# A change to a kernel

A Trainium2 kernel in raw Bass. Each change is traced through the code before it is run; then its result is given, and at the end why.

## The inputs

From the reference program:

~~~python
kernel_name = 'mk_adj_resnorm_d2_adj_r2_97d3ad'
~~~

The reference program's inputs, by name, type and shape:

~~~text
x: float32 [4096, 128]
adj: float32 [4096, 4096]
L0_gnn_W_proj: float32 [128, 128]
L0_gnn_b_proj: float32 [128]
L0_gnn_W_gcn: float32 [128, 128]
L0_gnn_b_gcn: float32 [128]
L1_gnn_node_weight: float32 [256, 128]
L1_gnn_node_bias: float32 [128]
L1_gnn_edge_weight: float32 [128, 128]
L1_gnn_edge_bias: float32 [128]
~~~

## The kernel

This version passes the check below. Parts that the changes do not touch are left out, as marked.

~~~python
import concourse.bass as bass
from concourse import mybir
from concourse.alu_op_type import AluOpType as ALU
from contextlib import ExitStack
import numpy as np
P = 128
SQ = 32
F = 128
TOP = 350
EPS = 1e-5
MAX8 = 8
RSQRT_SEED = 0x5F3759DF
NEWTON = 3
LN_STEPS = 5 + 3 * NEWTON
def build(nc, x, adj, w_proj, b_proj, w_gcn, b_gcn, node_w, node_b, edge_w, edge_b, out):
    f32, f32r, i32 = mybir.dt.float32, mybir.dt.float32r, mybir.dt.int32
# ... lines 17 to 31 stand in the diff
    SLOTS = 4
    HSLOTS = 4
    HPC = PIECES * HALVES
    SP_QUARTERS = range(QUARTERS // 2)
    ACT_QUARTERS = range(QUARTERS // 2, QUARTERS)
    LAST = (CHUNKS - 1, CHUNKS // 2 - 1, 1)
    SQ_POOL = HB * CH * 5 // 8
    PARTS = [(0, TILES // 2), (TILES // 2, TILES // 2)]
    TOGETHER = 3
    NORMS = 2 * CHUNKS + 1
    EARLY = 3
    ctx = ExitStack()
    with ctx:
# ... lines 45 to 50 left out
        shared_at = -(-nc.sbuf_base // SQ) * SQ
        sb("shared", [P, HSLOTS * HB * CH])
        masks = nc.alloc_sbuf_tensor_at("masks", [P, HSLOTS, HB, CH], f32r, offset=shared_at)
        early = nc.alloc_sbuf_tensor_at("early", [P, 2, N], f32, offset=shared_at)
        a_rows = sb("a_rows", [P, SLOTS, ROWSETS, PCOLS])
        a_cols = sb("a_cols", [P, HSLOTS, HB, CH])
        x_rows = sb("x_rows", [P, BLOCKS, F])
        rhs = sb("rhs", [P, BLOCKS, F])
        x1_hi = sb("x1_hi", [P, BLOCKS, F], f32r)
        x1_lo = sb("x1_lo", [P, BLOCKS, F], f32r)
# ... lines 61 to 65 left out
        y_rows = sb("y_rows", [P, TILES, F])
# ... lines 67 to 71 left out
        diag = sb("diag", [P, BLOCKS])
        ident = sb("ident", [P, P])
        ones = sb("ones", [P, P])
        bn = sb("bn", [P, TILES, 6])
        mean = sb("mean", [P, TILES])
        var = sb("var", [P, TILES])
        root = sb("root", [P, TILES])
        tmp = sb("tmp", [P, TILES])
        signs = sb("signs", [P, CHUNKS * PIECES])
        negs = sb("negs", [P, CHUNKS * PIECES])
        chunk_signs = sb("chunk_signs", [P, CHUNKS])
        over = sb("over", [P, CHUNKS])
# ... lines 84 to 88 left out
        to_rows = pb("to_rows", [P, TILES, F])
        to_cols = pb("to_cols", [P, CH])
        stage = [pb(f"stage{k}", [P, CH]) for k in range(4)]
        acc_m = stage[2:4]
        last_acc = [acc[LAST[2]], stage[0]]
        last_acc_m = [acc_m[LAST[2]], stage[1]]
# ... lines 95 to 111 stand in the diff
        def half_out(hs):
            return a_cols[:, hs, :, :].rearrange("p b (r i) -> p r b i", i=SQ)
        def flat(t, hs):
            return t[:, hs, :, :].rearrange("p b c -> p (b c)")
        def blk(t, b):
# ... lines 117 to 125 stand in the diff
            return t.rearrange("f (m q i) -> f q m i", q=QUARTERS, i=SQ)
        def part_of(cols, at, tiles):
            return cols.rearrange("p (q m i) -> p q m i", q=QUARTERS, i=SQ)[:, :, at:at + tiles, :]\
                .rearrange("p q m i -> p q (m i)")
        feat_t = early[:, 0, :]
# ... lines 131 to 134 left out
        g_small = row(3).rearrange("p (k f) -> p k f", f=F)
        g_pick, g_cols, g_gt, g_lt, g_sum, g_x, g_y = (g_small[:, k, :] for k in range(7))
        g_out = n_rows[:, 0, 0, :]
# ... lines 138 to 147 stand in the diff
        wl1_loaded = sem("wl1_loaded")
        a_loaded = [sem(f"a_loaded{k}") for k in range(SLOTS)]
        zeroed = sem("zeroed")
# ... lines 151 to 156 left out
        turned = [sem("turned_l0"), sem("turned_l1")]
# ... lines 158 to 160 left out
        masked = sem("masked")
        half_used = [sem("half_used_l0"), sem("half_used_l1")]
        signed = sem("signed")
        counted = sem("counted")
# ... lines 165 to 169 left out
        y_ready = sem("y_ready")
        y_step = sem("y_step")
        ln_step = sem("ln_step")
        normed = sem("normed")
        hi_ready = sem("hi_ready")
        lo_ready = sem("lo_ready")
# ... lines 176 to 198 left out
        def chunks(eng, body):
            body((0, 0, 0), None)
            with eng.Fori(0, (CHUNKS - 2) // 2) as pair:
# ... lines 202 to 209 stand in the diff
        turns, hids, rhss = ([(kind, g) for g in range(GROUPS)] for kind in ("turn", "hid", "rhs"))
        USES = turns[:2]
        for k in range(GROUPS):
# ... lines 213 to 215 left out
        HEAD = [stage[0][:], stage[1][:], stage[2][:], stage[3][:], to_cols[:],
                to_rows[:].rearrange("p t f -> p (t f)")]
        def bank_of(n):
            return HEAD[n % len(HEAD)]
        def count_of(kind, g):
            n = USES.index((kind, g))
            return sum(by_dve[:n + 1]) if by_dve[n] else n + 1 - sum(by_dve[:n + 1])
        def emptied(eng, n):
            if by_dve[n]:
                eng.wait_ge(stage_dve, count_of(*USES[n]))
# ... lines 226 to 239 stand in the diff
        block = ctx.enter_context(nc.Block())
        @block.gpsimd
        def _(pool):
# ... lines 243 to 247 left out
            def layer0(chunk, before):
                for h in range(HPC):
                    part = flat(a_cols, h % HSLOTS)[:, 0:SQ_POOL]
                    pool.wait_ge(turned[0], chunk[0] * HPC + h + 1)
                    nc.gpsimd.tensor_tensor(part, part, part, ALU.mult).then_inc(squared_pool, 1)
            chunks(pool, layer0)
        @block.sync
        def _(sp):
# ... lines 256 to 264 stand in the diff
            sp.dma_start(b_col[:, 0:1], b_proj.rearrange("(p a) -> p a", a=1)).then_inc(proj_loaded, 16)
# ... lines 266 to 315 stand in the diff
                        sp.dma_start(diag[:, 0:1], bass.AP(adj.tensor, t * (P * (N + 1)), [[N + 1, P], [1, 1]]))\
                            .then_inc(g_loaded[1], 16)
                    sp.wait_ge(normed, t + NORMS + ALL_TILES + 1)
                    sp.dma_start(out[bass.ds(t * P, P), :], g_out).then_inc(g_stored, 16)
                g_tiles(sp, g_load0)
                g_tiles(sp, g_load1)
                sp.wait_ge(g_stored, 16 * ALL_TILES)
        @block.scalar
        def _(act):
# ... lines 325 to 339 stand in the diff
            for n, (kind, g) in enumerate(USES):
                if by_dve[n]:
                    continue
                act.wait_ge(staged, n + 1)
                if kind == "hid":
# ... lines 345 to 351 stand in the diff
            act.wait_ge(gcn_loaded, 32)
            def relu_out(chunk):
                c, q, parity = chunk
                act.wait_ge(half_used[0], HPC * (c + 1))
# ... lines 356 to 364 stand in the diff
                    if h == 3 and before:
                        relu_out(before)
                    n = c * HPC + h
# ... lines 368 to 374 stand in the diff
                        high_part(before)
                    act.wait_ge(squared_act, n + 1)
                    act.wait_ge(squared_pool, n + 1)
                    nc.scalar.activation(a_cols[:, hs, :, :], a_cols[:, hs, :, :], ACT.Tanh)\
                        .then_inc(tanh_done, 1)
            chunks(act, layer0)
            relu_out(LAST)
            def layer1(chunk, before):
                c = chunk[0]
                for s in range(PIECES):
                    if s == 1 and before:
                        keep_sums(before)
                    if s == 0 and not before:
                        high_part(LAST)
                    piece = a_rows[:, s, :, :]
                    col = c * PIECES + s
                    act.wait_ge(turned[1], c * HPC + HALVES * (s + 1))
                    nc.scalar.activation(piece, piece, ACT.Sign, accum_out=signs[:, bass.ds(col, 1)])\
                        .then_inc(signed, 1)
                    act.wait_ge(signed, col + 1)
                    nc.scalar.activation(piece, piece, ACT.Relu, scale=-1.0,
# ... lines 396 to 402 stand in the diff
                nc.scalar.copy(by_tile(z_t[:]), by_set(acc[parity][:])).then_inc(sums_kept, 1)
            chunks(act, layer1)
            for part, (at, tiles) in enumerate(PARTS):
                act.wait_ge(last_summed, part + 1)
                nc.scalar.copy(by_tile(z_t[:])[:, :, at:at + tiles, :],
# ... lines 408 to 414 stand in the diff
        @block.vector
        def _(dve):
            def turn(layer, c, h):
                s, hs = h // HALVES, h % HSLOTS
                n = c * HPC + h
                if h % HALVES == 0 and not (layer == 1 and is_first(c)):
                    dve.wait_ge(a_loaded[s], 16 * QUARTERS * (c + layer * (CHUNKS - 1) + 1))
                if h >= HSLOTS or not is_first(c):
                    dve.wait_ge(half_used[layer], n + 1 - HSLOTS)
                elif layer == 1:
                    dve.wait_ge(half_used[0], HPC * CHUNKS + n + 1 - HSLOTS)
                nc.vector.transpose(half_out(hs), half_in(s, h % HALVES)).then_inc(turned[layer], 1)
                return n, hs
            for n, (kind, g) in enumerate(USES):
                if not by_dve[n]:
                    continue
                if kind == "rhs" and g in (4, 5, 7):
                    turn(0, 0, (4, 5, 7).index(g))
                dve.wait_ge(staged, n + 1)
                if kind == "turn":
                    nc.vector.tensor_copy(group(feat_t, g), bank_of(n)).then_inc(stage_dve, 1)
                else:
                    nc.vector.tensor_copy(rhs[:, g * TILES:(g + 1) * TILES, :],
                                          bank_of(n).rearrange("p (b f) -> p b f", f=F)).then_inc(stage_dve, 1)
            def norm(base, src, dst, tiles):
# ... lines 440 to 444 left out
                def variance():
# ... lines 446 to 450 left out
                    step(2, nc.vector.tensor_tensor(v, even[:, :, 2], odd[:, :, 2], ALU.add))
                    nc.vector.tensor_scalar(m, m, 0.5, None, ALU.mult)
                    nc.vector.tensor_scalar(v, v, 1.0 / F, EPS, ALU.mult, ALU.add)
                    step(3, nc.vector.scalar_tensor_tensor(out=t, in0=t, scalar=0.25, in1=t, op0=ALU.mult,
                                                           op1=ALU.mult))
                    step(4, nc.vector.tensor_tensor(v, v, t, ALU.add))
                    step(5, nc.vector.tensor_scalar(y.bitcast(i32), v.bitcast(i32), -0.5, float(RSQRT_SEED),
                                                    ALU.mult, ALU.add))
                def newton():
                    for n in range(NEWTON):
                        k = 6 + 3 * n
                        step(k, nc.vector.scalar_tensor_tensor(out=t, in0=y, scalar=-0.5, in1=y, op0=ALU.mult,
                                                               op1=ALU.mult))
                        step(k + 1, nc.vector.tensor_tensor(t, t, v, ALU.mult))
                        step(k + 2, nc.vector.scalar_tensor_tensor(out=y, in0=t, scalar=1.5, in1=y, op0=ALU.add,
                                                                   op1=ALU.mult))
                def scaled():
                    for k in range(tiles):
                        ins = nc.vector.tensor_scalar(dst(k), src(k), mean[:, k:k + 1], root[:, k:k + 1],
                                                      ALU.subtract, ALU.mult)
                    ins.then_inc(normed, 1)
                return variance, newton, scaled
# ... lines 473 to 488 stand in the diff
                    turn(0, chunk[0], h)
                    if h == 4 and before:
                        residual0(before)
                        norm0(before, 0)
                    if h == 5 and before:
                        norm0(before, 1)
                    if h == 6 and before:
                        norm0(before, 2)
                    if h == 7 and before:
                        low_part(before)
                    if chunk is LAST and h == 4:
                        dve.wait_ge(bias_staged, 1)
                        nc.vector.tensor_copy(bias_bc[:], stage[0][:, 0:2 * F].rearrange("p (k f) -> p k f", f=F))\
                            .then_inc(bias_ready, 1)
            chunks(dve, layer0)
            def before_layer1(h):
                if h == 3:
                    residual0(LAST)
                    norm0(LAST, 0)
                    norm0(LAST, 1)
                    norm0(LAST, 2)
                if h == 4:
                    low_part(LAST)
            def keep_sums_m(chunk):
                c, _, parity = chunk
                dve.wait_ge(half_used[1], HPC * (c + 1))
# ... lines 515 to 541 stand in the diff
                dve.wait_ge(last_summed, part + 1)
                nc.vector.tensor_copy(by_tile(sm_t[:])[:, :, at:at + tiles, :],
                                      last_acc_m[part][:, 0:tiles * P]
                                      .rearrange("f (q m i) -> f q m i", q=QUARTERS, i=SQ)).then_inc(sums_m_kept, 1)
            def last_norm(part):
                at, tiles = PARTS[part]
                y = y_rows[:, at:at + tiles, :]
                dve.wait_ge(rows_ready, 2 * CHUNKS + part)
                dve.wait_ge(y_step, CHUNKS)
                nc.vector.tensor_tensor(y, y, last_rows[part], ALU.add).then_inc(y_ready, 1)
                dve.wait_ge(y_ready, 2 * CHUNKS + part)
                if part == 0:
                    dve.wait_ge(stored[LAST[2]], 16 * QUARTERS * LAST[1])
                for step in norm(LN_STEPS * (2 * CHUNKS - 1 + part), lambda k: y[:, k, :],
                                 lambda k: n_rows[:, LAST[2], at + k, :], tiles):
                    step()
            def layer1(chunk, before):
                for h in range(HPC):
# ... lines 560 to 564 left out
                    dve.wait_ge(turned[1], n + 1)
                    nc.vector.tensor_scalar(masks[:, hs, :, :], a_cols[:, hs, :, :], 0.0, None, ALU.is_gt)\
                        .then_inc(masked, 1)
# ... lines 568 to 570 left out
            dve.wait_ge(counted, CHUNKS * PIECES)
# ... lines 572 to 580 left out
            nc.vector.reduce_sum(fails[0:SQ, 0:1], over[0:SQ, :], axis=mybir.AxisListType.X).then_inc(stats_step, 1)
# ... lines 582 to 591 left out
            dve.wait_ge(normed, NORMS)
            dve.wait_ge(stats_step, 6)
            nc.vector.memset(held_at[:], 0.0).then_inc(flag_ready, 1)
            with when_failed(dve):
# ... lines 596 to 599 left out
                def keep_largest(t):
                    base = t * SELECT_STEPS
                    dve.wait_ge(g_loaded[0], t * 32 + 32)
                    nc.vector.scalar_tensor_tensor(out=g_work, in0=g_in, scalar=0.0, in1=g_in, op0=ALU.max,
                                                   op1=ALU.mult).then_inc(g_squared, 1)
                    dve.wait_ge(g_tanh, t + 1)
                    nc.vector.tensor_copy(g_work, g_kept).then_inc(g_select, 1)
                    with dve.Fori(0, ROUNDS) as r:
# ... lines 608 to 620 left out
                    dve.wait_ge(g_select, done + 4)
                    nc.vector.tensor_tensor(g_kept, g_kept, g_work, ALU.subtract).then_inc(g_select, 1)
                    held(g_select, done + 5)
# ... lines 624 to 632 stand in the diff
                        if layer == 1:
                            nc.vector.tensor_scalar(g_gt, stage[0][:, 0:P], 0.0, None, ALU.is_gt)
                            last = nc.vector.tensor_scalar(g_lt, stage[0][:, 0:P], 0.0, None, ALU.is_lt)
                        last.then_inc(g_split, 1)
                        dve.wait_ge(g_product, n + 1)
                        dve.wait_ge(g_added, n + u + 1)
                        nc.vector.tensor_tensor(g_sum, g_sum, stage[1][:, 0:F], ALU.add).then_inc(g_added, 1)
                    dve.wait_ge(g_added, (u + 1) * (BLOCKS + 1))
# ... lines 641 to 647 stand in the diff
                    dve.wait_ge(g_y_step, t * 2 + 1)
                    nc.vector.scalar_tensor_tensor(out=g_y, in0=g_y, scalar=0.0, in1=g_x, op0=ALU.max,
                                                   op1=ALU.add).then_inc(g_y_step, 1)
# ... lines 651 to 657 stand in the diff
                g_tiles(dve, g_layer0)
                with dve.Fori(0, BLOCKS) as b:
                    nc.vector.tensor_copy(g_pick, feat_t[:, bass.ds(b * P, P)]).then_inc(g_w_picked, 1)
                    dve.wait_ge(g_w_product, b + 1)
                    for k, kept in enumerate((g_pos, g_neg, rhs)):
# ... lines 663 to 672 stand in the diff
                    dve.wait_ge(g_y_step, (t + ALL_TILES) * 2 + 1)
                    nc.vector.scalar_tensor_tensor(out=g_y, in0=bias_bc[:, 0, :], scalar=diag[:, 0:1],
                                                   in1=g_y, op0=ALU.mult, op1=ALU.add).then_inc(g_y_step, 1)
                    dve.wait_ge(g_y_step, (t + ALL_TILES) * 2 + 2)
                    g_norm(t + ALL_TILES)
                    held(g_stored, t * 16 + 16)
                    nc.vector.memset(held_at[:, 1:2], 0.0).then_inc(g_tile_free, 1)
                g_tiles(dve, g_layer1)
        @block.tensor
        def _(pe):
            pe.wait_ge(consts, 2)
            for n, (kind, g) in enumerate(USES):
# ... lines 685 to 687 left out
                if kind == "turn":
                    pe.wait_ge(x_loaded[g * TILES // PB], 16 * QUARTERS)
                    for k in range(TILES):
                        last = nc.tensor.transpose(bank[:, k * P:(k + 1) * P], x_rows[:, g * TILES + k, :], ident[:])
                elif kind == "hid":
# ... lines 693 to 695 left out
                    last = nc.tensor.matmul(bank, w_pg[:, 0, :], group(feat_t, g), start=True, stop=True)
                else:
# ... lines 698 to 700 left out
                    for k in range(TILES):
                        last = nc.tensor.matmul(bank[:, k * P:(k + 1) * P], blk(h_t, g * TILES + k),
                                                w_pg[:, 1, :], start=True, stop=True)
                last.then_inc(staged, 1)
            def turn_to_rows(chunk):
                c = chunk[0]
                pe.wait_ge(z_ready, c + 1)
                if not is_first(c):
                    pe.wait_ge(y_ready, c)
                for k in range(TILES):
                    last = nc.tensor.transpose(to_rows[:, k, :], z_t[:, k * P:(k + 1) * P], ident[:])
                last.then_inc(rows_ready, 1)
            def layer0(chunk, before):
                c, q, parity = chunk
                if not isinstance(c, int) or c > 1:
                    pe.wait_ge(z_ready, c - 1)
                for h in range(HPC):
                    n = c * HPC + h
# ... lines 719 to 725 stand in the diff
                            .then_inc(bias_staged, 1)
                    pe.wait_ge(tanh_done, n + 1)
                    for k in range(HB):
                        b = h * HB + k
                        last = nc.tensor.matmul(acc[parity][:], rhs[:, b, :], a_cols[:, h % HSLOTS, k, :],
                                                start=(b == 0), stop=(b == BLOCKS - 1))
                    last.then_inc(half_used[0], 1)
                    if h == 0 and before:
                        turn_to_rows(before)
            chunks(pe, layer0)
            def products(sums, sums_m, b, cols, mask):
                nc.tensor.matmul(sums, x_rows[:, b, :], cols, start=(b == 0), stop=(b == BLOCKS - 1))
                nc.tensor.matmul(sums_m, x1_hi[:, b, :], mask, start=(b == 0), stop=False)
                return nc.tensor.matmul(sums_m, x1_lo[:, b, :], mask, start=False, stop=(b == BLOCKS - 1))
            def block_products(parity, h, k):
                return products(acc[parity][:], acc_m[parity][:], h * HB + k, a_cols[:, h % HSLOTS, k, :],
                                masks[:, h % HSLOTS, k, :])
            def weigh(rows, at, tiles):
                for k in range(tiles):
                    nc.tensor.matmul(rows[:, k, :], blk(z_t, at + k), w_pne[:, 2, :], start=True, stop=False)
                    last = nc.tensor.matmul(rows[:, k, :], blk(sm_t, at + k), w_pne[:, 0, :], start=False, stop=True)
                last.then_inc(rows_ready, 1)
            def chunk_rows(chunk):
                c = chunk[0]
                pe.wait_ge(sums_kept, c + 1)
                pe.wait_ge(sums_m_kept, c + 1)
# ... lines 752 to 778 stand in the diff
                if chunk is LAST:
                    last_chunk(before)
# ... lines 781 to 787 left out
                for h in range(HPC):
                    pe.wait_ge(masked, c * HPC + h + 1)
                    for k in range(HB):
                        last = block_products(parity, h, k)
                    last.then_inc(half_used[1], 1)
                    if h == 0:
                        chunk_rows(before)
            def last_chunk(before):
                apart = HPC - TOGETHER
                def half_products(h, part):
                    at, tiles = PARTS[part]
                    for k in range(HB):
                        last = products(last_acc[part][:, 0:tiles * P], last_acc_m[part][:, 0:tiles * P], h * HB + k,
# ... lines 801 to 803 left out
                def part_rows(part):
                    at, tiles = PARTS[part]
                    pe.wait_ge(sums_kept, CHUNKS + part)
                    pe.wait_ge(sums_m_kept, CHUNKS + part)
                    if part == 0:
                        pe.wait_ge(y_ready, 2 * CHUNKS - 1)
                    weigh(last_rows[part], at, tiles)
                pe.wait_ge(sums_kept, LAST[0] - 1)
                pe.wait_ge(sums_m_kept, LAST[0] - 1)
                for h in range(apart):
                    pe.wait_ge(masked, LAST[0] * HPC + h + 1)
                    half_products(h, 0)
                    half_products(h, 1).then_inc(half_used[1], 1)
                    if h == 0:
                        chunk_rows(before)
                for h in range(apart, HPC):
                    pe.wait_ge(masked, LAST[0] * HPC + h + 1)
                    last = half_products(h, 0)
                last.then_inc(last_summed, 1)
                pe.wait_ge(stats_step, 1)
                for q in range(QUARTERS):
                    last = nc.tensor.matmul(stats_at[0:SQ, 0:CHUNKS], ident[:, q * SQ:(q + 1) * SQ], chunk_signs[:],
                                            start=(q == 0), stop=(q == QUARTERS - 1))
                last.then_inc(stats_pe, 1)
                half_products(apart, 1)
                pe.wait_ge(stats_step, 4)
                nc.tensor.matmul(stats_at[0:1, CHUNKS:CHUNKS + 2], ones[:, 0:1], fails[:], start=True, stop=True)\
                    .then_inc(stats_pe, 1)
                part_rows(0)
                for h in range(apart + 1, HPC):
                    last = half_products(h, 1)
                last.then_inc(last_summed, 1)
                part_rows(1)
            chunks(pe, layer1)
            with when_failed(pe):
                def g_contract(layer, u):
                    with pe.Fori(0, BLOCKS) as b:
                        n = u * BLOCKS + b
                        pe.wait_ge(g_picked, n + 1)
                        nc.tensor.transpose(stage[0][:, 0:P], g_pick, ident[:]).then_inc(g_turned, 1)
                        pe.wait_ge(g_split, n + 1)
                        parts = [(g_cols, rhs)] + [(g_gt, g_pos), (g_lt, g_neg)] * layer
                        for k, (cols, operand) in enumerate(parts):
# ... lines 847 to 853 stand in the diff
                g_tiles(pe, g_layer0)
                with pe.Fori(0, BLOCKS) as b:
# ... lines 856 to 862 stand in the diff
                g_tiles(pe, g_layer1)
_INS = ['x', 'adj', 'L0_gnn_W_proj', 'L0_gnn_b_proj', 'L0_gnn_W_gcn', 'L0_gnn_b_gcn', 'L1_gnn_node_weight',
# ... lines 865 to 879 left out
~~~

## The check

Each version is built for the chip and then run in the instruction-level simulator with its race detector on. The run must end, and the outputs must be finite and agree with the reference within bounds. A version can fail by a data race, a semaphore race, a deadlock, NaN or inf, wrong values, a read of memory that it has not written, or a refusal by the build. The simulator fills memory that was never written with NaN and refuses most reads of bytes that still belong to an earlier tile.

## Change 1, to the kernel above

~~~diff
--- before.py
+++ after.py
@@ -17,15 +17,15 @@
     ACT = mybir.ActivationFunctionType
     N = adj.shape[0]
     QUARTERS = P // SQ
-    QUARTER = N // QUARTERS
+    SPAN = N // 4
     BLOCKS = N // P
     CH = 512
     CHUNKS = N // CH
     ROWSETS = CH // SQ
     TILES = CH // P
     ALL_TILES = N // P
-    PIECES = 4
-    PCOLS = QUARTER // PIECES
+    PIECES = N // SPAN
+    PCOLS = SPAN // QUARTERS
     HALVES = 2
     HB = PCOLS // HALVES // SQ
     PB = HB * HALVES
@@ -95,17 +95,21 @@
         stats_at = acc[1 - LAST[2]]
         last_rows = [to_rows[:, 0:PARTS[0][1], :],
                      to_cols[:, 0:PARTS[1][1] * F].rearrange("p (t f) -> p t f", f=F)]
-        adj_sets = adj.rearrange("(r c i) k -> (c i) r k", c=CHUNKS, i=SQ)
-        x_blocks = x.rearrange("(q b j) f -> q j b f", q=QUARTERS, j=SQ)
-        out_sets = out.rearrange("(q m c i) f -> q (c i) m f", q=QUARTERS, m=TILES, i=SQ)
+        x_blocks = x.rearrange("(s q b j) f -> s q j b f", q=QUARTERS, b=PB, j=SQ)
         def quarter_of(s, q):
             return a_rows[SQ * q:SQ * (q + 1), s, :, :]
-        def quarter_in(c, s, q):
-            return adj_sets[bass.ds(c * SQ, SQ), :, q * QUARTER + s * PCOLS:q * QUARTER + (s + 1) * PCOLS]
+        def quarter_in(rows, s, q):
+            span, half = rows
+            src = adj[bass.ds(span * SPAN, SPAN), s * SPAN + q * PCOLS:s * SPAN + (q + 1) * PCOLS]
+            return src.rearrange("(r h i) k -> h i r k", h=2, i=SQ)[half]
+        def rows_out(rows, q):
+            span, half = rows
+            dst = out[bass.ds(span * SPAN + q * PCOLS, PCOLS), :]
+            return dst.rearrange("(m h i) f -> h i m f", h=2, i=SQ)[half]
         def x_of(g, q):
             return x_rows[SQ * q:SQ * (q + 1), g * PB:(g + 1) * PB, :]
         def x_in(g, q):
-            return x_blocks[q][:, g * PB:(g + 1) * PB, :]
+            return x_blocks[g][q]
         def half_in(slot, h):
             w = PCOLS // HALVES
             return a_rows[:, slot, :, h * w:(h + 1) * w].rearrange("p r (b j) -> p r b j", j=SQ)
@@ -117,9 +121,12 @@
             return t[:, b * P:(b + 1) * P]
         def group(t, g):
             return t[:, g * CH:(g + 1) * CH]
-        def rows_at(t, c):
-            return t[:].rearrange("p (m c) f -> p m c f", c=CHUNKS)[:, :, bass.ds(c, 1), :]\
-                .rearrange("p m o f -> p m (o f)")
+        def rows_at(t, rows):
+            span, half = rows
+            return t[:, bass.ds(span * PB, PB), :].rearrange("p (m h) f -> h p m f", h=2)[half]
+        def diag_at(rows, m):
+            span, half = rows
+            return diag[:, bass.ds(span * PB + 2 * m + half, 1)]
         def by_set(t):
             return t.rearrange("f (q m i) -> f q m i", q=QUARTERS, i=SQ)
         def by_tile(t):
@@ -138,10 +145,10 @@
         g_pos = a_cols[:, 0:2, :, :].rearrange("p s b c -> p (s b c)").rearrange("p (b f) -> p b f", f=F)
         g_neg = a_cols[:, 2:4, :, :].rearrange("p s b c -> p (s b c)").rearrange("p (b f) -> p b f", f=F)
         def g_blk(t):
-            return t.rearrange("p (q b j) -> p b q j", q=QUARTERS, j=SQ)
-        def g_nodes(q, s):
-            t = feat_t.rearrange("f (b q j) -> f q b j", q=QUARTERS, j=SQ)
-            return t[:, q, bass.ds(s * QUARTERS, QUARTERS), :]
+            return t.rearrange("p (s q b j) -> p s b q j", q=QUARTERS, b=PB, j=SQ)
+        def g_nodes(span, q, e):
+            t = feat_t.rearrange("f (s e b q j) -> f s e q b j", e=PB // TILES, b=TILES, q=QUARTERS, j=SQ)
+            return t[:, bass.ds(span, 1), e, bass.ds(q, 1), :, :].rearrange("f a c b j -> f (a c b) j")
         x_loaded = [sem(f"x_loaded{g}") for g in range(PIECES)]
         proj_loaded = sem("proj_loaded")
         gcn_loaded = sem("gcn_loaded")
@@ -202,8 +209,11 @@
                 body((pair * 2 + 1, pair, 1), (pair * 2, pair, 0))
                 body((pair * 2 + 2, pair + 1, 0), (pair * 2 + 1, pair, 1))
             body(LAST, (CHUNKS - 2, CHUNKS // 2 - 1, 0))
-        def rows_of(chunk):
-            return chunk[0] * -1 + (CHUNKS - 1)
+        def rows_of(layer, chunk):
+            return (chunk[1] * -1 + (PIECES - 1), 1 - chunk[2]) if layer else (chunk[1], chunk[2])
+        def next_of(chunk):
+            c, span, parity = chunk
+            return c + 1, span + parity, 1 - parity
         def is_first(c):
             return isinstance(c, int) and c == 0
         GROUPS = BLOCKS // TILES
@@ -226,14 +236,14 @@
             else:
                 eng.wait_ge(stage_act, count_of(*USES[n]))
         def g_tiles(eng, body):
-            with eng.Fori(0, QUARTERS) as q:
-                with eng.Fori(0, TPQ) as s:
-                    body(q * TPQ + s, q, s)
+            with eng.Fori(0, PIECES) as span:
+                with eng.Fori(0, QUARTERS) as q:
+                    for e in range(PB // TILES):
+                        body(span * PB + q * 2 + e, (span, q, e))
         def when_failed(eng):
             eng.wait_ge(flag_ready, 1)
             failed = eng.value_load(flag[0:1, 0:1], min_val=0, max_val=1)
             return eng.If(failed > 0)
-        TPQ = ALL_TILES // QUARTERS
         ROUNDS = TOP // MAX8
         REST = TOP - ROUNDS * MAX8
         SELECT_STEPS = 2 * ROUNDS + 5
@@ -256,9 +266,9 @@
             def load_x(g):
                 for q in SP_QUARTERS:
                     sp.dma_start(x_of(g, q), x_in(g, q)).then_inc(x_loaded[g], 16)
-            def load_piece(layer, c, s):
+            def load_piece(rows, s):
                 for q in SP_QUARTERS:
-                    sp.dma_start(quarter_of(s, q), quarter_in(c * -1 + (CHUNKS - 1) if layer else c, s, q))\
+                    sp.dma_start(quarter_of(s, q), quarter_in(rows, s, q))\
                         .then_inc(a_loaded[s], 16)
             load_x(0)
             sp.dma_start(w_pg[:, 0, :], w_proj).then_inc(proj_loaded, 16)
@@ -266,50 +276,54 @@
             for g in range(1, PIECES):
                 load_x(g)
             for s in range(PIECES):
-                load_piece(0, 0, s)
+                load_piece((0, 0), s)
             for k, b in enumerate((node_b, edge_b, b_gcn)):
                 sp.dma_start(b_row[:, k, :], b.rearrange("(a f) -> a f", a=1)).then_inc(wl1_loaded, 16)
             sp.dma_start(w_pne[:, 0:2, :], node_w.rearrange("(s p) f -> p s f", p=P)).then_inc(wl1_loaded, 16)
             sp.dma_start(w_pne[:, 2, :], edge_w).then_inc(wl1_loaded, 16)
             with nc.allow_non_contiguous_dma(reason="the diagonal"):
-                for q in range(QUARTERS):
-                    sp.dma_start(diag[SQ * q:SQ * (q + 1), :],
-                                 bass.AP(adj.tensor, q * QUARTER * (N + 1), [[N + 1, SQ], [SQ * (N + 1), BLOCKS]]))\
-                        .then_inc(wl1_loaded, 16)
-            with sp.Fori(1, CHUNKS) as c:
+                for span in range(PIECES):
+                    for q in range(QUARTERS):
+                        at = (span * SPAN + q * PCOLS) * (N + 1)
+                        sp.dma_start(diag[SQ * q:SQ * (q + 1), span * PB:(span + 1) * PB],
+                                     bass.AP(adj.tensor, at, [[N + 1, SQ], [SQ * (N + 1), PB]]))\
+                            .then_inc(wl1_loaded, 16)
+            def layer0(chunk, before):
+                if chunk is LAST:
+                    return
                 for s in range(PIECES):
-                    sp.wait_ge(turned[0], HPC * (c - 1) + HALVES * (s + 1))
-                    load_piece(0, c, s)
+                    sp.wait_ge(turned[0], HPC * chunk[0] + HALVES * (s + 1))
+                    load_piece(rows_of(0, next_of(chunk)), s)
+            chunks(sp, layer0)
             def store(chunk):
                 c, _, parity = chunk
                 sp.wait_ge(normed, CHUNKS + c + 1)
                 for q in range(QUARTERS):
-                    sp.dma_start(out_sets[q][bass.ds(rows_of(chunk) * SQ, SQ), :, :],
+                    sp.dma_start(rows_out(rows_of(1, chunk), q),
                                  n_rows[SQ * q:SQ * (q + 1), parity, :, :]).then_inc(stored[parity], 16)
             def layer1(chunk, before):
                 if chunk is LAST:
                     store(before)
                     return
-                c = chunk[0]
                 for s in range(PIECES):
-                    sp.wait_ge(counted, PIECES * c + s + 1)
-                    load_piece(1, c + 1, s)
+                    sp.wait_ge(counted, PIECES * chunk[0] + s + 1)
+                    load_piece(rows_of(1, next_of(chunk)), s)
                 if before:
                     store(before)
             chunks(sp, layer1)
             for k, (at, tiles) in enumerate(PARTS):
                 sp.wait_ge(normed, NORMS - len(PARTS) + k + 1)
                 for q in range(QUARTERS):
-                    sp.dma_start(out_sets[q][0:SQ, at:at + tiles, :],
+                    sp.dma_start(rows_out(rows_of(1, LAST), q)[:, at:at + tiles, :],
                                  n_rows[SQ * q:SQ * (q + 1), LAST[2], at:at + tiles, :]).then_inc(stored[LAST[2]], 16)
             sp.wait_ge(stored[0], 16 * QUARTERS * (CHUNKS // 2))
             sp.wait_ge(stored[1], 16 * QUARTERS * (CHUNKS // 2 + 1))
             with when_failed(sp):
-                def g_load0(t, q, s):
+                def g_load0(t, at):
                     sp.wait_ge(g_tile_free, t + 1)
                     sp.dma_start(g_in, adj[bass.ds(t * P, P), :]).then_inc(g_loaded[0], 16)
                     sp.dma_start(g_x, x[bass.ds(t * P, P), :]).then_inc(g_loaded[0], 16)
-                def g_load1(t, q, s):
+                def g_load1(t, at):
                     sp.wait_ge(g_tile_free, t + ALL_TILES + 1)
                     sp.dma_start(g_in, adj[bass.ds(t * P, P), :]).then_inc(g_loaded[1], 16)
                     with nc.allow_non_contiguous_dma(reason="the diagonal"):
@@ -325,15 +339,15 @@
             def load_x(g):
                 for q in ACT_QUARTERS:
                     act.dma_start(x_of(g, q), x_in(g, q)).then_inc(x_loaded[g], 16)
-            def load_piece(c, s):
+            def load_piece(rows, s):
                 for q in ACT_QUARTERS:
-                    act.dma_start(quarter_of(s, q), quarter_in(c, s, q)).then_inc(a_loaded[s], 16)
+                    act.dma_start(quarter_of(s, q), quarter_in(rows, s, q)).then_inc(a_loaded[s], 16)
             load_x(0)
             act.dma_start(w_pg[:, 1, :], w_gcn).then_inc(gcn_loaded, 16)
             act.dma_start(b_col[:, 1:2], b_gcn.rearrange("(p a) -> p a", a=1)).then_inc(gcn_loaded, 16)
             for g in range(1, PIECES):
                 load_x(g)
-            load_piece(0, 0)
+            load_piece((0, 0), 0)
             act.wait_ge(consts, 2)
             nc.scalar.activation(signs[:, 0:1], ones[:, 0:1], ACT.Tanh)
             act.wait_ge(proj_loaded, 32)
@@ -345,7 +359,7 @@
                     nc.scalar.activation(group(h_t, g), bank_of(n), ACT.Tanh, bias=b_col[:, 0:1])\
                         .then_inc(stage_act, 1)
                     if g in (1, 3, 6):
-                        load_piece(0, 1 + (1, 3, 6).index(g))
+                        load_piece((0, 0), 1 + (1, 3, 6).index(g))
                 else:
                     nc.scalar.copy(rhs[:, g * TILES:(g + 1) * TILES, :],
                                    bank_of(n).rearrange("p (b f) -> p b f", f=F)).then_inc(stage_act, 1)
@@ -356,9 +370,9 @@
                 nc.scalar.activation(by_tile(z_t[:]), by_set(acc[parity][:]), ACT.Relu, bias=b_col[:, 1:2])\
                     .then_inc(z_ready, 1)
             def high_part(chunk):
-                c = chunk[0]
-                act.wait_ge(normed, c + 1)
-                nc.scalar.copy(rows_at(x1_hi, c), rows_at(x_rows, c)).then_inc(hi_ready, 1)
+                rows = rows_of(0, chunk)
+                act.wait_ge(normed, chunk[0] + 1)
+                nc.scalar.copy(rows_at(x1_hi, rows), rows_at(x_rows, rows)).then_inc(hi_ready, 1)
             def layer0(chunk, before):
                 c = chunk[0]
                 for h in range(HPC):
@@ -368,7 +382,7 @@
                     hs = h % HSLOTS
                     act.wait_ge(turned[0], n + 1)
                     if h % HALVES == HALVES - 1 and chunk is not LAST:
-                        load_piece(c + 1, h // HALVES)
+                        load_piece(rows_of(0, next_of(chunk)), h // HALVES)
                     rest = flat(a_cols, hs)[:, SQ_POOL:]
                     nc.scalar.activation(rest, rest, ACT.Square).then_inc(squared_act, 1)
                     if h == HPC - 1 and before:
@@ -396,7 +410,7 @@
                                          accum_out=negs[:, bass.ds(col, 1)]).then_inc(counted, 1)
                     if chunk is not LAST:
                         act.wait_ge(counted, col + 1)
-                        load_piece(rows_of(chunk) - 1, s)
+                        load_piece(rows_of(1, next_of(chunk)), s)
             def keep_sums(chunk):
                 c, q, parity = chunk
                 act.wait_ge(half_used[1], HPC * (c + 1))
@@ -408,7 +422,7 @@
                                last_acc[part][:, 0:tiles * P].rearrange("f (q m i) -> f q m i", q=QUARTERS, i=SQ))\
                     .then_inc(sums_kept, 1)
             with when_failed(act):
-                def g_layer0(t, q, s):
+                def g_layer0(t, at):
                     act.wait_ge(g_squared, t + 1)
                     nc.scalar.activation(g_kept, g_work, ACT.Tanh).then_inc(g_tanh, 1)
                 g_tiles(act, g_layer0)
@@ -473,16 +487,16 @@
             def residual0(chunk):
                 c = chunk[0]
                 dve.wait_ge(rows_ready, c + 1)
-                nc.vector.tensor_tensor(y_rows[:], to_rows[:], rows_at(x_rows, c), ALU.add).then_inc(y_ready, 1)
+                nc.vector.tensor_tensor(y_rows[:], to_rows[:], rows_at(x_rows, rows_of(0, chunk)), ALU.add).then_inc(y_ready, 1)
                 dve.wait_ge(y_ready, c + 1)
             def norm0(chunk, part):
                 c = chunk[0]
-                kept = rows_at(x_rows, c)
+                kept = rows_at(x_rows, rows_of(0, chunk))
                 norm(LN_STEPS * c, lambda k: y_rows[:, k, :], lambda k: kept[:, k, :], TILES)[part]()
             def low_part(chunk):
-                c = chunk[0]
-                dve.wait_ge(hi_ready, c + 1)
-                nc.vector.tensor_tensor(rows_at(x1_lo, c), rows_at(x_rows, c), rows_at(x1_hi, c).bitcast(f32),
+                rows = rows_of(0, chunk)
+                dve.wait_ge(hi_ready, chunk[0] + 1)
+                nc.vector.tensor_tensor(rows_at(x1_lo, rows), rows_at(x_rows, rows), rows_at(x1_hi, rows).bitcast(f32),
                                         ALU.subtract).then_inc(lo_ready, 1)
             def layer0(chunk, before):
                 for h in range(0 if before else EARLY, HPC):
@@ -515,27 +529,27 @@
                 nc.vector.tensor_copy(by_tile(sm_t[:]), by_set(acc_m[parity][:])).then_inc(sums_m_kept, 1)
             def norm1(chunk, part):
                 c, q, parity = chunk
-                r = rows_of(chunk)
+                rows = rows_of(1, chunk)
                 if part == 0:
                     dve.wait_ge(rows_ready, CHUNKS + c + 1)
                     for k in range(TILES):
                         ins = nc.vector.scalar_tensor_tensor(out=y_rows[:, k, :], in0=bias_bc[:, 0, :],
-                                                             scalar=diag[:, bass.ds(r + CHUNKS * k, 1)],
+                                                             scalar=diag_at(rows, k),
                                                              in1=to_rows[:, k, :], op0=ALU.mult, op1=ALU.add)
                     ins.then_inc(y_step, 1)
                     dve.wait_ge(y_step, c + 1)
-                    nc.vector.tensor_tensor(y_rows[:], y_rows[:], rows_at(x_rows, r), ALU.add).then_inc(y_ready, 1)
+                    nc.vector.tensor_tensor(y_rows[:], y_rows[:], rows_at(x_rows, rows), ALU.add).then_inc(y_ready, 1)
                     dve.wait_ge(y_ready, CHUNKS + c + 1)
                 if part == 2 and (not isinstance(c, int) or c > 1):
                     dve.wait_ge(stored[parity], q * (16 * QUARTERS))
                 norm(LN_STEPS * (CHUNKS + c), lambda k: y_rows[:, k, :], lambda k: n_rows[:, parity, k, :],
                      TILES)[part]()
             def last_biases():
-                r = rows_of(LAST)
+                rows = rows_of(1, LAST)
                 for k in range(TILES):
                     ins = nc.vector.scalar_tensor_tensor(out=y_rows[:, k, :], in0=bias_bc[:, 0, :],
-                                                         scalar=diag[:, r + CHUNKS * k:r + CHUNKS * k + 1],
-                                                         in1=rows_at(x_rows, r)[:, k, :], op0=ALU.mult, op1=ALU.add)
+                                                         scalar=diag_at(rows, k),
+                                                         in1=rows_at(x_rows, rows)[:, k, :], op0=ALU.mult, op1=ALU.add)
                 ins.then_inc(y_step, 1)
             def last_sums_m(part):
                 at, tiles = PARTS[part]
@@ -624,9 +638,11 @@
                 def g_contract(layer, u):
                     rows = g_blk(g_kept if layer == 0 else g_in)
                     nc.vector.memset(g_sum, 0.0).then_inc(g_added, 1)
-                    with dve.Fori(0, BLOCKS) as b:
-                        n = u * BLOCKS + b
-                        nc.vector.tensor_copy(g_pick.rearrange("p (q j) -> p q j", j=SQ), rows[:, b, :, :])\
+                    with dve.Fori(0, PIECES) as s, dve.Fori(0, PB) as k:
+                        n = u * BLOCKS + s * PB + k
+                        nc.vector.tensor_copy(g_pick.rearrange("p (q j) -> p q j", j=SQ),
+                                              rows[:, bass.ds(s, 1), bass.ds(k, 1), :, :]
+                                              .rearrange("p a c q j -> p (a c q) j"))\
                             .then_inc(g_picked, 1)
                         dve.wait_ge(g_turned, n + 1)
                         last = nc.vector.tensor_copy(g_cols, stage[0][:, 0:P])
@@ -641,7 +657,7 @@
                 def g_norm(u):
                     for part in norm((u + NORMS) * LN_STEPS, lambda k: g_y, lambda k: g_out, 1):
                         part()
-                def g_layer0(t, q, s):
+                def g_layer0(t, at):
                     keep_largest(t)
                     g_contract(0, t)
                     nc.vector.tensor_tensor(g_y, g_sum, bias_bc[:, 1, :], ALU.add).then_inc(g_y_step, 1)
@@ -651,7 +667,7 @@
                     dve.wait_ge(g_y_step, t * 2 + 2)
                     g_norm(t)
                     dve.wait_ge(g_row_turned, t + 1)
-                    nc.vector.tensor_copy(g_nodes(q, s), to_cols[:, 0:P].rearrange("f (b j) -> f b j", j=SQ))\
+                    nc.vector.tensor_copy(g_nodes(*at), to_cols[:, 0:P].rearrange("f (b j) -> f b j", j=SQ))\
                         .then_inc(g_x1_kept, 1)
                     held(g_x1_kept, t + 1)
                     nc.vector.memset(held_at[:, 1:2], 0.0).then_inc(g_tile_free, 1)
@@ -663,10 +679,10 @@
                         last = nc.vector.tensor_copy(kept[:, b, :], stage[0][:, k * F:(k + 1) * F])
                     last.then_inc(g_w_kept, 1)
                 dve.wait_ge(g_w_kept, BLOCKS)
-                def g_layer1(t, q, s):
+                def g_layer1(t, at):
                     dve.wait_ge(g_loaded[1], t * 32 + 32)
                     g_contract(1, t + ALL_TILES)
-                    nc.vector.tensor_copy(g_pick.rearrange("f (b j) -> f b j", j=SQ), g_nodes(q, s))\
+                    nc.vector.tensor_copy(g_pick.rearrange("f (b j) -> f b j", j=SQ), g_nodes(*at))\
                         .then_inc(g_x1_picked, 1)
                     dve.wait_ge(g_x1_turned, t + 1)
                     nc.vector.tensor_tensor(g_y, g_sum, to_cols[:, 0:P], ALU.add).then_inc(g_y_step, 1)
@@ -719,7 +735,7 @@
                     if not before:
                         emptied(pe, USES.index(("rhs", h)))
                     if chunk is LAST and h == 0:
-                        pe.wait_ge(wl1_loaded, 16 * 9)
+                        pe.wait_ge(wl1_loaded, 16 * (5 + PIECES * QUARTERS))
                         nc.tensor.matmul(stage[0][:, 0:F], ones[0:1, :], b_row[:, 0, :], start=True, stop=False)
                         nc.tensor.matmul(stage[0][:, 0:F], ones[0:1, :], b_row[:, 1, :], start=False, stop=True)
                         nc.tensor.matmul(stage[0][:, F:2 * F], ones[0:1, :], b_row[:, 2, :], start=True, stop=True)\
@@ -752,27 +768,16 @@
                 pe.wait_ge(y_ready, CHUNKS + c)
                 weigh(to_rows, 0, TILES)
             def first_chunk():
-                parity, late = 0, CHUNKS - 1
-                pe.wait_ge(lo_ready, late)
-                pe.wait_ge(masked, 1)
-                block_products(parity, 0, 0)
-                turn_to_rows(LAST)
-                for k in range(1, HB):
-                    last = block_products(parity, 0, k)
-                last.then_inc(half_used[1], 1)
-                pe.wait_ge(masked, 2)
-                for k in range(HB - 1):
-                    block_products(parity, 1, k)
-                pe.wait_ge(masked, 3)
-                for k in range(HB - 1):
-                    block_products(parity, 2, k)
-                pe.wait_ge(lo_ready, late + 1)
-                block_products(parity, 1, HB - 1).then_inc(half_used[1], 1)
-                block_products(parity, 2, HB - 1).then_inc(half_used[1], 1)
-                for h in range(3, HPC):
+                for h in range(HPC):
+                    if h == 0:
+                        pe.wait_ge(lo_ready, CHUNKS - 1)
+                    if h == HPC - HALVES:
+                        pe.wait_ge(lo_ready, CHUNKS)
                     pe.wait_ge(masked, h + 1)
                     for k in range(HB):
-                        last = block_products(parity, h, k)
+                        last = block_products(0, h, k)
+                        if h == 0 and k == 0:
+                            turn_to_rows(LAST)
                     last.then_inc(half_used[1], 1)
             def layer1(chunk, before):
                 c, q, parity = chunk
@@ -847,7 +852,7 @@
                             last = nc.tensor.matmul(stage[1][:, 0:F], cols, operand[:, b, :], start=(k == 0),
                                                     stop=(k == len(parts) - 1))
                         last.then_inc(g_product, 1)
-                def g_layer0(t, q, s):
+                def g_layer0(t, at):
                     g_contract(0, t)
                     pe.wait_ge(normed, t + NORMS + 1)
                     nc.tensor.transpose(to_cols[:, 0:P], g_out, ident[:]).then_inc(g_row_turned, 1)
@@ -856,7 +861,7 @@
                     pe.wait_ge(g_w_picked, b + 1)
                     nc.tensor.matmul(stage[0][:, 0:3 * F], g_pick, w_pne[:].rearrange("p k f -> p (k f)"),
                                      start=True, stop=True).then_inc(g_w_product, 1)
-                def g_layer1(t, q, s):
+                def g_layer1(t, at):
                     g_contract(1, t + ALL_TILES)
                     pe.wait_ge(g_x1_picked, t + 1)
                     nc.tensor.transpose(to_cols[:, 0:P], g_pick, ident[:]).then_inc(g_x1_turned, 1)
~~~

### Trace

1. Hunks in order.
- Header: `QUARTER` becomes `SPAN = N // 4`, `PIECES = N // SPAN`, `PCOLS = SPAN // QUARTERS`.
- Views: `x_blocks`, `quarter_in`, `rows_out`, `x_in`; then `rows_at` and the new `diag_at`.
- Fallback views `g_blk`, `g_nodes`.
- `rows_of(layer, chunk)` and `next_of`; `g_tiles` gets loops over span and q with e unrolled.
- SP: loads and stores by `(span, half)`, 16 diagonal DMAs, and the layer 0 loop through `chunks`.
- ACT: the same row pairs in `load_piece`, `high_part`.
- DVE: `residual0`, `norm0`, `low_part`, `norm1`, `last_biases`, `g_contract`, `g_layer0/1`.
- PE: the `wl1_loaded` count, a rewritten `first_chunk`, new signatures.

2. Sizes. The constants (`rhs` g up to 7, `emptied(... ("rhs", h))` for every h of `HPC`) fit N = 4096. Then SPAN 1024, PIECES 4, PCOLS 256, HB 4, PB 8, BLOCKS 32, CHUNKS 8, ROWSETS 16, HPC 8. The old QUARTER 1024 gave PCOLS 256 as well, so no tile grows.

3. Do adjacency columns meet the same nodes as x? `x_in(g, q)` puts node g*1024 + q*256 + b*32 + j at partition 32q+j, block 8g+b. `quarter_in` puts column s*1024 + q*256 + k at partitions 32q.., slot s. The 32x32 transposes of `half_in` make partition 32q+j of half h, block k hold column s*1024 + q*256 + ((h%2)*4+k)*32 + j, which is global block 8s+(h%2)*4+k. PE uses `h * HB + k`: h=5, k=2 gives 22, and 8*2+4+2 is 22. The contraction order agrees.

4. Do output rows agree? `(r h i) k` over 1024 rows makes row = span*1024 + 64r + 32half + i, r in 0..15. `by_set` splits r = 4q+m, giving span*1024 + 256q + 64m + 32half + i, at tile m, partition 32q+i. `rows_at` picks block span*8+2m+half, whose node is span*1024 + 256q + 32(2m+half) + i: equal. `rows_out` starts at span*1024+q*256 and splits 256 as m=4, h=2, i=32: equal. Shapes are [32,16,256] for loads and [32,4,128] for stores on both sides.

5. Diagonal. The DMA base is (span*1024+q*256)*(N+1), steps N+1 over i and 32(N+1) over 8 blocks. `diag_at` reads span*8+2m+half, matching step 4. Increments: 3 bias rows, 2 weights, 16 diagonals are 21, and `5 + PIECES * QUARTERS` is 21, so the wait is 336, the full total. An intermediate count proves nothing for a DMA in the Trainium skill's page on DMA; this wait asks for everything.

6. Chunk sequence. `(0,0,0)`, then pair 0: (1,0,1),(2,1,0), pair 1: (3,1,1),(4,2,0), pair 2: (5,2,1),(6,3,0), then LAST (7,3,1). `next_of` on (0,0,0) gives (1,0,1), on (3,1,1) gives (4,2,0), on (6,3,0) gives (7,3,1). Layer 1 rows: c=0 gives (3,1), exactly the rows left in `a_rows` after layer 0's LAST; c=3 gives (2,0), row chunk 4; LAST gives (0,0). Next of (5,2,1) gives (0,1), row chunk 1. Spans stay within 0..3.

7. SP layer 0. The old loop waited `HPC * (c - 1) + HALVES * (s + 1)` for c 1..7. The new one waits `HPC * chunk[0] + HALVES * (s + 1)` for chunks 0..6 and returns on LAST. For chunk 6, s=3: 56 on both sides. Each `a_loaded[s]` still gets four DMAs a chunk, two per queue, and DVE waits for 64 per chunk. ACT's halves likewise follow `turned[0] >= n+1` at odd h.

8. `first_chunk`: does PE read x1 or `x_rows` before they are written? Row chunk 6 owns blocks 24,26,28,30 and row chunk 7 owns 25,27,29,31. `lo_ready >= 7` at h=0 covers row chunks 0..6. Halves 0..5 read blocks 0..23. At h=6, `HPC - HALVES`, `lo_ready >= 8` comes before blocks 24..31. `low_part(LAST)` follows `norm0(LAST)` on DVE and waits for `hi_ready`, 8, so all three operands are complete. DVE's late writes to 25..31 and PE's early reads of 0..23 do not even share a range.

9. Does that order lock? PE h=0 needs masked 1, then `turn_to_rows(LAST)` needs z_ready 8 and y_ready 7. ACT runs `relu_out(LAST)` before layer 1, and DVE runs residual 6 during layer 0's last chunk. DVE at h=3 needs rows_ready 8, available from PE h=0. ACT's `high_part(LAST)` needs normed 8, given by DVE at h=3; DVE at h=4 needs hi_ready 8. `turn(1,0,4..7)` needs half_used[1] 1..4, from PE halves 0..3, none of which needs lo_ready 8. PE h=6 waits on something DVE produces at h=4. The exact position of `before_layer1` within the layer 1 body is left out; either side of that body's turn satisfies this chain.

10. Bank state in `first_chunk`: `turn_to_rows(LAST)` sits between block 0 and block 1, writing `to_rows`, another bank than `acc[0]` and `stage[2]`. The open groups keep their bits, because clearing is confined to the written bank by the Trainium skill's page on PSUM. Starts at b=0 and stop at b=31 remain single.

11. Reuse in layer 0: `norm0` of a chunk writes blocks interleaved with its sibling's. Can it meet ACT's `high_part` of the sibling? DVE waits hi_ready in `low_part(before)` at h=7 before the next chunk's norm at h=4, so those accesses are ordered.

12. Fallback. Tile t = span*8+2q+e starts at span*1024+256q+128e; its nodes have local block 4e+b, partition group q. `g_nodes` selects (span, e, b, q, j) from `feat_t`, whose columns are block, q, j: agreement. `g_blk` gives columns s, q, b, j, and n = u*32+s*8+k matches PE's b. Semaphore formulas see t in 0..31 order and n in rising order still. Both views give [P,4,32].

13. Is any view illegal? `"p a c q j -> p (a c q) j"` merges count-1 dims with strides 1024 and 32 into a q stride of 256; a count of 1 adds no step, so a regular pattern exists. Whether the builder merges them is not shown. `[half]` removes a leading non-partition dim, leaving partitions in dim 0 as the skill's SBUF page requires. `half` is always a Python integer. Later uses of removed names in hidden lines cannot be judged.

14. Weighing: addressing, counts and order close in each place. The riskiest new access is PE's read of blocks 24..31 in the first layer 1 chunk, closed by `pe.wait_ge(lo_ready, CHUNKS)` at `h == HPC - HALVES`. What remains is the builder's treatment of count-1 merges. The forecast is a pass.

Verdict before the run: it passes the check (chance of passing: 84 in 100).

### Result

The version was refused by the build.

~~~text
AssertionError: Cannot rearrange SBTensorHandle or PSumTensorHandle across different partitions
  line 209, in chunks: body((pair * 2 + 1, pair, 1), (pair * 2, pair, 0))
  line 389, in layer0: high_part(before)
  line 375, in high_part: nc.scalar.copy(rows_at(x1_hi, rows), rows_at(x_rows, rows)).then_inc(hi_ready, 1)
  line 126, in rows_at: return t[:, bass.ds(span * PB, PB), :].rearrange("p (m h) f -> h p m f", h=2)[half]
~~~

## Trying a fix

The message refuses a rearrange of an SBUF or PSUM tensor across partitions. Its innermost line, 126 in `rows_at`, takes `t[:, bass.ds(span * PB, PB), :]`, whose dim 0 is the 128 partitions, and asks for `"p (m h) f -> h p m f"`. That puts `h`, a factor of the block dim, ahead of `p`. The trailing `[half]` would bring `p` back to the front, but the rearrange is refused before it. ACT reaches this first in `high_part(before)` at line 389, under the first `body` of the pair loop at line 209. The change's rewrite of `rows_at` set it off. A repair must keep `p` leading while choosing every second block. `quarter_in` and `rows_out` also lead with `h`, but on DRAM tensors, and `g_nodes` and `g_blk` keep the partition first.

~~~diff
--- before.py
+++ after.py
@@ -124,5 +124,5 @@
         def rows_at(t, rows):
             span, half = rows
-            return t[:, bass.ds(span * PB, PB), :].rearrange("p (m h) f -> h p m f", h=2)[half]
+            return t[:, bass.ds(span * PB, PB), :].rearrange("p (m h) f -> p m h f", h=2)[:, :, half, :]
         def diag_at(rows, m):
             span, half = rows
~~~

The patched view keeps partitions in dim 0, and the integer index on `h` leaves [128, 4, 128] at blocks span*8+2m+half, the same elements that step 4 checked. All users of `rows_at` share the one line, and no count or space changes. The build stopped on ACT, so DVE and PE are still unbuilt: the count-1 merges in `g_contract` and `g_nodes`, with strides that do not nest, and the deeper fallback loops could be refused next. A pass is still likelier. Chance of passing: 77 in 100.

The patched version passed the check.

The run confirms the cause: with `p` kept in front the build goes through and the check passes; the patched version was not run on a chip. The patch cures the fault for the check, with the same blocks selected, no wait added and nothing of the change given up. The forecast's doubts, the count-1 merges and the deeper fallback loops, were not refused. No other printed place needs mending.

## Why change 1 failed

The rule that decides the case comes from the message: a rearrange of an `SBTensorHandle` or `PSumTensorHandle` must not move the partition axis, whatever a later index would restore. The Trainium skill's page on SBUF, which takes partitions from dim 0 alone, agrees in spirit but speaks of an instruction's operand. Before the change these lines were protected by a pattern that kept `p` first, `"p (m c) f -> p m c f"`.

On a chip. The build refuses this version, so no program exists and nothing reaches a chip.

The trace in hindsight. Step 13 went wrong. It asked whether any view is illegal and answered, for `rows_at`, with "`[half]` removes a leading non-partition dim, leaving partitions in dim 0", judging only the final access pattern. It assumed that the builder tolerates an intermediate view with partitions in dim 1. The printed lines gave a contrast: every other printed rearrange of an on-chip tensor, old and new, keeps the partition letter first (`"p b (r i) -> p r b i"`, `"f (m q i) -> f q m i"`), while `h` leads in DRAM views. Step 4 checked the same line for block numbers alone.

Step 13 also named the count-1 merges as a doubt, and step 14 called them all that remained, which was false: the rearrange in `rows_at` was still to be refused. The patched version leaves them as they were and passes the build, so the builder accepts them.

Step 11's reason is loose. Sibling chunks use different blocks of `x_rows`, even and odd, so the `hi_ready` wait is not needed for that pair.

To carry over. When a change adds a view of an SBUF or PSUM tensor, check that each intermediate `rearrange` keeps the partition axis first, not only the final slice; an idiom that is fine on a DRAM tensor may be refused there.
